# A change to a kernel

A Trainium2 kernel in raw Bass for eight cores. Each change is traced through the code before it is run; then its result is given, and at the end why.

## The inputs

From the reference program:

~~~python
kernel_name = 'mk_prb_d1_jaxref_1024_09bb2d'
def setup_inputs(seed: int = 0):
    np.random.seed(seed)
    _w = jnp.asarray
    def _L0_attn_setup():
        import jax, jax.numpy as jnp
        from jax import lax
        import numpy as np
        import math
        EMBED_DIM = 1024
        NUM_HEADS = 16
        REDUCTION = 2
        key = jax.random.key(seed)
        ks = jax.random.split(key, 11)
        B, N, C = (2, 4096, EMBED_DIM)
        s = 1.0 / math.sqrt(C)
        return {'x': jax.random.normal(ks[0], (B, N, C), jnp.float32), 'q_w': jax.random.normal(ks[1], (C, C), jnp.float32) * s, 'q_b': jax.random.normal(ks[2], (C,), jnp.float32) * s, 'k_w': jax.random.normal(ks[3], (C, C), jnp.float32) * s, 'k_b': jax.random.normal(ks[4], (C,), jnp.float32) * s, 'v_w': jax.random.normal(ks[5], (C, C), jnp.float32) * s, 'v_b': jax.random.normal(ks[6], (C,), jnp.float32) * s, 'conv_w': jax.random.normal(ks[7], (C, 1, 3), jnp.float32) * 0.5, 'conv_b': jax.random.normal(ks[8], (C,), jnp.float32) * 0.1, 'out_w': jax.random.normal(ks[9], (C, C), jnp.float32) * s, 'out_b': jax.random.normal(ks[10], (C,), jnp.float32) * s}
    _L0_attn_in = _L0_attn_setup()
    def _L0_ffn_setup():
        import jax, jax.numpy as jnp
        import numpy as np
        H = 1024
        I = 4096
        E = 4
        LN_EPS = 1e-12
        def _layer_norm(x, gamma, beta, eps=LN_EPS):
            mu = jnp.mean(x, axis=-1, keepdims=True)
            var = jnp.mean(jnp.square(x - mu), axis=-1, keepdims=True)
            return (x - mu) * jax.lax.rsqrt(var + eps) * gamma + beta
        key = jax.random.key(seed)
        ks = jax.random.split(key, 8)
        B, S = (4, 512)
        scale = 0.02
        return {'hidden_states': jax.random.normal(ks[0], (B, S, H), jnp.float32), 'W_router': jax.random.normal(ks[1], (H, E), jnp.float32) * scale, 'W1': jax.random.normal(ks[2], (E, H, I), jnp.float32) * scale, 'b1': jax.random.normal(ks[3], (E, I), jnp.float32) * scale, 'Wo': jax.random.normal(ks[4], (I, H), jnp.float32) * scale, 'bo': jax.random.normal(ks[5], (H,), jnp.float32) * scale, 'ln_gamma': jnp.ones((H,), jnp.float32), 'ln_beta': jnp.zeros((H,), jnp.float32)}
    _L0_ffn_in = _L0_ffn_setup()
    _d = {
        "L0_attn_x": _L0_attn_in["x"],
        "L0_attn_q_w": _L0_attn_in["q_w"],
        "L0_attn_q_b": _L0_attn_in["q_b"],
        "L0_attn_k_w": _L0_attn_in["k_w"],
        "L0_attn_k_b": _L0_attn_in["k_b"],
        "L0_attn_v_w": _L0_attn_in["v_w"],
        "L0_attn_v_b": _L0_attn_in["v_b"],
        "L0_attn_conv_w": _L0_attn_in["conv_w"],
        "L0_attn_conv_b": _L0_attn_in["conv_b"],
        "L0_attn_out_w": _L0_attn_in["out_w"],
        "L0_attn_out_b": _L0_attn_in["out_b"],
        "L0_ffn_W_router": _L0_ffn_in["W_router"],
        "L0_ffn_W1": _L0_ffn_in["W1"],
        "L0_ffn_b1": _L0_ffn_in["b1"],
        "L0_ffn_Wo": _L0_ffn_in["Wo"],
        "L0_ffn_bo": _L0_ffn_in["bo"],
        "L0_ffn_ln_gamma": _L0_ffn_in["ln_gamma"],
        "L0_ffn_ln_beta": _L0_ffn_in["ln_beta"],
    }
    _x0 = _d["L0_attn_x"]
    _d["L0_attn_x"] = jax.random.normal(jax.random.fold_in(jax.random.key(seed), 1), (16, 2048, 1024), dtype=_x0.dtype)
    del _x0
    return _d
~~~

## The kernel

This version passes the check below. Parts that the changes do not touch are left out, as marked.

~~~python
import numpy as np
import contextlib
import concourse.bass as bass
import concourse.mybir as mybir
from concourse.bass_utils import run_bass_kernel_spmd
F32 = mybir.dt.float32
BF16 = mybir.dt.bfloat16
I32 = mybir.dt.int32
U8 = mybir.dt.uint8
AF = mybir.ActivationFunctionType
ALU = mybir.AluOpType
AX = mybir.AxisListType
N_CORES = 8
D = 1024
CC = 8
NE = 4
NIS = 8
# ... lines 18 to 27 left out
class Emitter:
    def __init__(self):
        self.ops = {e: [] for e in ENGS}
    def emit(self, eng, fn, waits=(), incs=()):
        ws = tuple((s, v) for (s, v) in waits if v and v > 0)
# ... lines 33 to 35 left out
    def run(self, eng_name, eng):
        for fn, waits, incs in self.ops[eng_name]:
            for s, v in waits:
# ... lines 39 to 70 left out
        np.asarray(inputs["L0_attn_v_b"], np.float32),
    ], axis=0))
    d["eye"] = np.eye(128, dtype=np.float32)
    d["tri"] = f(np.triu(np.ones((128, 128), np.float32), 1))
    return d
# ... lines 76 to 81 stand in the diff
    NKC = KEYS // 128
    NQB = seq // 512
    NTOK = nb * seq
    TILE = 256
    NJ = (NTOK + NE * (TILE - 1)) // TILE
    NSL = NJ * (TILE // 128)
    NW1SLOT = 6
    NPAIR = NQB * HP
    nc = bass.Bass("TRN2", target_bir_lowering=False)
    def din(name, shape, dt=F32):
        return nc.dram_tensor(name, shape, dt, kind="ExternalInput").ap()
    def dint(name, shape, dt):
        return nc.dram_tensor(name, shape, dt, kind="Internal").ap()
    x_d = din("x", [NTOK, D])
    out_d = nc.dram_tensor("out", [NTOK, D], F32, kind="ExternalOutput").ap()
    qwT_d, kwT_d, vwT_d, owT_d = [din(n, [128, CC * D]) for n in ("qwT", "kwT", "vwT", "owT")]
# ... lines 98 to 101 left out
    b1_d = din("b1", [NE * 128, 32])
    wo_d = din("wo", [NIS, 128, 4 * D])
    rows_d = din("rows", [5, D])
    tri_d, eye_d = din("tri", [128, 128]), din("eye", [128, 128])
    scrW1 = dint("scrW1", [NE * NIS * 128, CC * 512], BF16)
# ... lines 107 to 120 stand in the diff
    sXNB = [mksem(f"sXNB{i}") for i in range(2)]
    sSTL = [mksem(f"sSTL{i}") for i in range(3)]
    sSTS = [mksem(f"sSTS{i}") for i in range(3)]
    sW1 = [mksem(f"sW1_{i}") for i in range(6)]
    sWo = [mksem(f"sWo{i}") for i in range(NIS)]
    sB1 = [mksem(f"sB1_{i}") for i in range(2)]
    sXB = [mksem(f"sXB{i}") for i in range(3)]
    sXG = [mksem(f"sXG{i}") for i in range(2)]
    sXA = [mksem(f"sXA{i}") for i in range(2)]
    sYO = [mksem(f"sYO{i}") for i in range(2)]
    sT, sSC, sV, sG = mksem("sT"), mksem("sSC"), mksem("sV"), mksem("sG")
    own = {"tensor": sT, "scalar": sSC, "vector": sV, "gpsimd": sG}
    E = Emitter()
    K = Tok()
    def op(eng, fn, waits=(), inc=True):
        E.emit(eng, fn, waits=list(waits), incs=[(own[eng], 1)] if inc else [])
        return (own[eng], own[eng].n)
    def dma(eng, fn, sem, waits=()):
        E.emit(eng, fn, waits=list(waits), incs=[(sem, 16)])
        return (sem, sem.n)
# ... lines 141 to 147 left out
    perm = sb("perm", [128, NSL], I32)
# ... lines 149 to 159 left out
    def place(name, shape, dt, off):
        with contextlib.ExitStack() as c:
            if off:
                c.enter_context(nc.sbuf_tensor("pad_" + name, [128, off], U8))
            return c.enter_context(nc.sbuf_tensor(name, shape, dt))
    def bank(name, shape, dt, at):
        with contextlib.ExitStack() as c:
            if at:
                c.enter_context(nc.psum_tensor("pad_" + name, [128, at * 512], F32))
            return c.enter_context(nc.psum_tensor(name, shape, dt))
    KB = 1024
    O_QT, O_KT, O_V, O_OW, O_QW, O_VW, O_KW, O_ROWS = [k * KB for k in (0, 32, 48, 64, 80, 96, 112, 128)]
    O_XNT = 144 * KB
# ... lines 173 to 176 left out
    O_STG = O_RC + 2 * KB
# ... lines 178 to 180 left out
    ow = place("ow", [128, CC * D], BF16, O_OW)
    qw = place("qw", [128, CC * D], BF16, O_QW)
    vw = place("vw", [128, CC * D], BF16, O_VW)
    kw = place("kw", [128, CC * D], BF16, O_KW)
    wrb = place("wrb", [128, NE, D], F32, O_KW)
    row = [place(f"row{i}", [128, D], F32, O_ROWS + i * 4 * KB) for i in range(4)]
    xnT = [place(f"xnT{i}", [128, CC, 520], BF16, O_XNT + i * 8320) for i in range(2)]
# ... lines 188 to 193 left out
    otp = [place(f"otp{i}", [128, HP, 512], BF16, O_OTP + i * 8 * KB) for i in range(2)]
    rc = place("rc", [128, 512], F32, O_RC)
    stg = [place(f"stg{i}", [128, D], F32, O_STG + i * 4 * KB) for i in range(3)]
    ps_s = [bank(f"ps_s{i}", [128, 1024], F32, 2 * i) for i in range(2)]
    ps_q = [bank(f"ps_q{i}", [128, 512], F32, i) for i in range(4)]
    ps_a = [bank(f"ps_a{i}", [128, 512], F32, 4 + 2 * i) for i in range(2)]
    ps_m = [bank(f"ps_m{i}", [128, 512], F32, 5 + 2 * i) for i in range(2)]
    ps_t = {i: bank(f"ps_t{i}", [128, CC, 128], BF16, i) for i in (5, 7)}
    m_const = None
    for dst, src in [(eye_bf, eye_d), (qb_sb, qb_d), (kb_sb, kb_d), (convw_sb, convw_d), (convb_sb, convb_d)]:
        m_const = dma("gpsimd", lambda g, d_=dst, s_=src: g.dma_start(d_[:, :], s_[:, :]), sCONST)
    op("vector", lambda v: v.memset(mhalf[:, :], -0.5))
# ... lines 206 to 213 stand in the diff
    q_last, kv_last, conv_last = {}, {}, {}
    def a_load(gt):
        s_ = ring["n"] % 4
        ring["n"] += 1
        m = dma("sync", lambda s, s_=s_: s.dma_start(row[s_][:, :], x_d[gt * 128:(gt + 1) * 128, :]),
                sX[s_], ring["free"][s_])
        tile_in[gt] = [s_, m]
    def a_stats(gt):
        s_, m = tile_in[gt]
        for h in range(2):
            m2 = op("vector", lambda v, h_=h: v.bn_stats(
                lst[:, s_, 6 * h_:6 * h_ + 6], row[s_][:, h_ * 512:(h_ + 1) * 512]), [m])
        m = op("vector", lambda v: v.bn_aggr(lmv[:, s_, :], lst[:, s_, :]), [m2])
        m = op("vector", lambda v: v.tensor_scalar(
            lrs[:, s_, 0:1], lmv[:, s_, 1:2], LN1_EPS, None, op0=ALU.add), [m])
        m = op("gpsimd", lambda g: g.tensor_tensor(
            lrs[:, s_, 1:2], lrs[:, s_, 0:1], mhalf[:, 0:1], op=ALU.pow), [m])
        tile_in[gt].append(m)
    def a_norm(gt):
        s_, _, m = tile_in[gt]
        x2 = gt % 2
        m = op("vector", lambda v: v.tensor_scalar(
            lrs[:, s_, 2:3], lmv[:, s_, 0:1], lrs[:, s_, 1:2], -1.0, op0=ALU.mult, op1=ALU.mult), [m])
        m1 = op("scalar", lambda s: s.activation(
            row[s_][:, :], row[s_][:, :], AF.Identity, bias=lrs[:, s_, 2:3], scale=lrs[:, s_, 1:2]), [m])
        xn_at[gt] = dma("sync", lambda s: s.dma_start(xn_d[gt * 128:(gt + 1) * 128, :], row[s_][:, :]),
                        sXN[s_], [m1])
        m2 = op("scalar", lambda s: s.copy(xnb[x2][:, :], row[s_][:, :]), [m1] + ring["xnb"][x2])
        xnb_at[gt] = dma("sync", lambda s: s.dma_start(xnb_d[gt * 128:(gt + 1) * 128, :], xnb[x2][:, :]),
                         sXNB[x2], [m2])
        ring["free"][s_] = [xn_at[gt], m2]
        tile_in[gt].append(m2)
    def a_transpose(gt, at):
        b, t = divmod(gt, NT)
        blk, q = t // 4, t % 4
        x2, dst = gt % 2, xnT[(t // 4) % 2]
        gb = b * NQB + blk
        m2 = tile_in[gt][3]
        for cc in range(CC):
            m = op("tensor", lambda t_, c=cc: t_.transpose(
                ps_t[at][:, c, :], xnb[x2][:, c * 128:(c + 1) * 128], eye_bf[:, :]),
                ([m2, m_const] + K.bank[at]) if cc == 0 else [], inc=cc == CC - 1)
        ring["xnb"][x2] = [m, xnb_at[gt]]
        w = [m]
        if gb >= 2:
            w.append(q_last[gb - 2])
        me = op("vector", lambda v: v.tensor_copy(dst[:, :, 8 + q * 128:8 + (q + 1) * 128], ps_t[at][:, :, :]), w)
        K.bank[at] = [me]
        if q == 0 and blk == 0:
            op("vector", lambda v: v.memset(dst[:, :, 7:8], 0.0), w)
        if q == 3:
            xnt_at[gb] = me
            if blk < NQB - 1:
                w = [me]
                if gb >= 1:
                    w.append(q_last[gb - 1])
                op("vector", lambda v: v.tensor_copy(
                    xnT[(blk + 1) % 2][:, :, 7:8], dst[:, :, 519:520]), w)
    qev, kev, vev = {}, {}, {}
    s_last, pv_last = {}, {}
    qr = [0]
    def acc_bank():
        r = qr[0] % 4
        qr[0] += 1
        return r
    xd_free = [[], []]
    conv_m = {}
    def conv(b, blk, cc):
        x = xnT[blk % 2]
        i = cc % 2
        gb = b * NQB + blk
        w = [xnt_at[gb], m_const]
        if cc == 0:
            w = w + xd_free[blk % 2] + ([pv_last[b - 1]] if b else [])
        m = op("vector", lambda v: v.tensor_scalar(
            ctmp[2 * i][:, :], x[:, cc, 7:518:2], convw_sb[:, 3 * cc:3 * cc + 1], convb_sb[:, cc:cc + 1],
            op0=ALU.mult, op1=ALU.add), w)
        m = op("vector", lambda v: v.scalar_tensor_tensor(
            ctmp[2 * i + 1][:, :], x[:, cc, 8:519:2], convw_sb[:, 3 * cc + 1:3 * cc + 2], ctmp[2 * i][:, :],
            op0=ALU.mult, op1=ALU.add), [m])
        conv_m[gb] = op("vector", lambda v: v.scalar_tensor_tensor(
            xd[blk % 2][:, cc, :], x[:, cc, 9:520:2], convw_sb[:, 3 * cc + 2:3 * cc + 3], ctmp[2 * i + 1][:, :],
            op0=ALU.mult, op1=ALU.add), [m])
    def q_group(b, blk, oc):
        gb = b * NQB + blk
        r = acc_bank()
        for cc in range(CC):
            m = op("tensor", lambda t, c=cc: t.matmul(
                ps_q[r][:, :], qw[:, c * D + oc * 128:c * D + (oc + 1) * 128], xnT[blk % 2][:, c, 8:520],
                start=(c == 0), stop=(c == CC - 1)),
                ([W["q"], xnt_at[gb]] + K.bank[r]) if cc == 0 else [], inc=cc == CC - 1)
        q_last[gb] = m
        w = [m, m_const] + ([s_last[(b - 1, blk)]] if b else [])
        qev[(b, blk)] = op("scalar", lambda s: s.activation(
            qT[:, blk, oc, :], ps_q[r][:, :], AF.Identity, bias=qb_sb[:, oc:oc + 1]), w)
        K.bank[r] = [qev[(b, blk)]]
    def k_group(b, blk, oc):
        gb = b * NQB + blk
        r = acc_bank()
        for cc in range(CC):
            m = op("tensor", lambda t, c=cc: t.matmul(
                ps_q[r][:, 0:256], kw[:, c * D + oc * 128:c * D + (oc + 1) * 128], xd[blk % 2][:, c, :],
                start=(c == 0), stop=(c == CC - 1)),
                ([W["k"], conv_m[gb]] + K.bank[r]) if cc == 0 else [], inc=cc == CC - 1)
        kv_last["k", gb] = m
        w = [m, m_const] + ([s_last[(b - 1, NQB - 1)]] if b else [])
        kev[(b, blk)] = op("scalar", lambda s: s.activation(
            kT[:, oc, blk * 256:(blk + 1) * 256], ps_q[r][:, 0:256], AF.Identity, bias=kb_sb[:, oc:oc + 1]), w)
        K.bank[r] = [kev[(b, blk)]]
    def v_group(b, blk, kt, oh):
        gb = b * NQB + blk
        r = acc_bank()
        for cc in range(CC):
            m = op("tensor", lambda t, c=cc: t.matmul(
                ps_q[r][:, :], xd[blk % 2][:, c, kt * 128:(kt + 1) * 128],
                vw[:, c * D + oh * 512:c * D + (oh + 1) * 512], start=(c == 0), stop=(c == CC - 1)),
                ([W["v"], conv_m[gb]] + K.bank[r]) if cc == 0 else [], inc=cc == CC - 1)
        kv_last["v", gb] = m
        xd_free[blk % 2] = [m]
        w = [m, W["vb"]] + ([pv_last[b - 1]] if b else [])
        vev[(b, blk)] = op("vector", lambda v: v.tensor_tensor(
# ... lines 335 to 376 stand in the diff
                    accum_out=lg[:, t_ * NE + e_:t_ * NE + e_ + 1]), [m, W["wr"], q_last[(b + 1) * NQB - 1], (sV, sV.n)])
                ring["free"][s_] = [me]
                yield True
        K.router = me
        for e in range(NE):
            dst = masks_all[:, b * NT * NE + e:(b + 1) * NT * NE:NE]
            first = True
            for j in range(NE):
# ... lines 385 to 387 left out
                to = dst if first else mtmp[:, :]
# ... lines 389 to 394 left out
        K.masks = m
    cast = {"n": 0}
    stn = [0]
    stg_free = [[], [], []]
    out_x = {}
    otp_at, op_last = {}, {}
    def load_out_x(gt):
        s_ = stn[0] % 3
        stn[0] += 1
        out_x[gt] = (s_, dma("sync", lambda s: s.dma_start(stg[s_][:, :], x_d[gt * 128:(gt + 1) * 128, :]),
                             sSTL[s_], stg_free[s_]))
    def out_unit(b, qb, u, si):
        tt, oh = divmod(u, 2)
        gt = b * NT + qb * 4 + tt
        for oc in range(CC):
            m = op("tensor", lambda t, o=oc: t.matmul(
                ps_a[si][:, :], otp[qb % 2][:, o, tt * 128:(tt + 1) * 128],
                ow[:, o * D + oh * 512:o * D + (oh + 1) * 512], start=(o == 0), stop=(o == CC - 1)),
                ([otp_at[(b, qb)], W["o"]] + K.bank[4 + 2 * si]) if oc == 0 else [], inc=oc == CC - 1)
        op_last[(b, qb)] = m
        s_, mx = out_x[gt]
        m = op("vector", lambda v: v.tensor_tensor(
            stg[s_][:, oh * 512:(oh + 1) * 512], ps_a[si][:, :], stg[s_][:, oh * 512:(oh + 1) * 512], op=ALU.add),
# ... lines 418 to 432 stand in the diff
            w = [e_at[g - 2]] if g >= 2 else K.bank[2 * (g % 2)] + K.bank[2 * (g % 2) + 1]
            if hp == 0 and kc == 0:
                w = w + [qev[(b, qb)]]
            if g < NKC:
                w = w + [kev[(b, kc // 2)]]
            for h in range(2):
                m = op("tensor", lambda t, h_=h: t.matmul(
                    ps_s[g % 2][:, h_ * 512:(h_ + 1) * 512],
                    kT[64 * h_:64 * (h_ + 1), hp, kc * 128:(kc + 1) * 128],
                    qT[64 * h_:64 * (h_ + 1), qb, hp, :], start=True, stop=True), w if h == 0 else [], inc=h == 1)
# ... lines 443 to 452 left out
        def values(g):
            P, kc = divmod(g, NKC)
# ... lines 455 to 466 left out
            for h in range(2):
                m = op("tensor", lambda t, h_=h: t.matmul(
                    ps_m[si][64 * h_:64 * (h_ + 1), :], ones64[:, :],
                    pbuf[g % 4][:, h_ * 512:(h_ + 1) * 512], start=(kc == 0), stop=(kc == NKC - 1)),
                    inc=h == 1)
# ... lines 472 to 489 left out
        for g in range(NG):
            P, kc = divmod(g, NKC)
            qb, hp = divmod(P, HP)
            if kc == 0 and cast["n"] < NE * NIS and (P % 4 < 3 if b == 0 else P % 2 == 0):
                cast["n"] += 1
                dma("gpsimd", lambda g_, p_=cast["n"] - 1: g_.dma_start(
                    scrW1[p_ * 128:(p_ + 1) * 128, :], w1_d[p_, :, :]), sCAST, [(sT, sT.n)])
            expo(g)
            if g + 2 < NG:
# ... lines 499 to 510 stand in the diff
        at = [O_XNT]
        def rsb(name, shape, dt=F32):
            t = place("rt_" + name, shape, dt, at[0])
            at[0] += (shape[1] * 4 + 31) // 32 * 32
            return t
        tri = rsb("tri", [128, 128])
        onesf = rsb("ones", [128, 128])
        pre = rsb("pre", [128, NM])
        cum = [rsb(f"cum{i}", [128, NM]) for i in range(2)]
        tot = rsb("tot", [128, NM])
        cnt = rsb("cnt", [128, 4 * NE])
# ... lines 522 to 547 stand in the diff
        op("tensor", lambda t: t.matmul(pp[:, 0, :], tri[:, :], masks_all[:, :], start=True, stop=True),
           [m_tri, K.masks, m_fill] + K.bank[a], inc=False)
        m_pt = op("tensor", lambda t: t.matmul(pp[:, 1, :], onesf[:, :], masks_all[:, :], start=True, stop=True))
        dve(lambda v: v.tensor_copy(pre[:, :], pp[:, 0, :]), [m_pt])
        K.bank[a] = [dve(lambda v: v.tensor_copy(tot[:, :], pp[:, 1, :]))]
        dve(lambda v: v.tensor_copy(cum[0][:, :], tot[:, :]))
        yield "sum"
        cur, sh = 0, 1
        while sh < NTT:
# ... lines 557 to 563 left out
        inc = cum[cur]
# ... lines 565 to 583 left out
        K.texp = dve(lambda v: v.tensor_copy(texp[:, :], jf[:, NJ:2 * NJ]))
        yield "texp"
        dve(lambda v: v.tensor_scalar(cnt[:, 3 * NE:4 * NE], cnt[:, 2 * NE:3 * NE], float(TILE), None, op0=ALU.mult))
        dve(lambda v: v.tensor_tensor(pre[:, :], pre[:, :], inc[:, :], op=ALU.add))
        dve(lambda v: v.tensor_tensor(pre[:, :], pre[:, :], tot[:, :], op=ALU.subtract))
        for e in range(NE):
            dve(lambda v, e_=e: v.tensor_scalar(
                pre[:, e_:NM:NE], pre[:, e_:NM:NE], cnt[:, 3 * NE + e_:3 * NE + e_ + 1], None, op0=ALU.add))
        dve(lambda v: v.tensor_tensor(pre[:, :], pre[:, :], masks_all[:, :], op=ALU.mult))
        dve(lambda v: v.tensor_reduce(posf[:, 0:NTT], pre.rearrange("p (t e) -> p t e", e=NE), axis=AX.X, op=ALU.add))
        yield "slot"
        dve(lambda v: v.tensor_copy(posi[:, 0:NTT], posf[:, 0:NTT]))
        dve(lambda v: v.tensor_scalar(posi[:, NTT:2 * NTT], posi[:, 0:NTT], 7, None, op0=ALU.arith_shift_right))
# ... lines 597 to 611 stand in the diff
    xb = place("ff_xb", [128, 3, 2, D], BF16, O_ROWS)
    xg = place("ff_xg", [128, 2, CC, TILE], BF16, O_XNT)
    it = place("ff_it", [128, 3, 4, TILE], BF16, O_XNT + 8 * KB)
    yb = place("ff_yb", [128, 2, 2, D], F32, O_OW)
    xr = place("ff_xr", [128, 2, 2, D], F32, O_OTP)
    xa = place("ff_xa", [128, 2, D], F32, O_P)
    gam, bet, bo = [place("ff_" + n, [128, D], F32, O_STG + i * 4 * KB) for i, n in enumerate(("gam", "bet", "bo"))]
    pu = [bank(f"ff_pu{i}", [128, 2, TILE], F32, i) for i in range(3)]
    ptr = bank("ff_pt", [128, CC, 128], BF16, 3)
    py = bank("ff_py", [128, 4, 512], F32, 4)
    def row_bc(i):
        return rows_d[i:i + 1, :].broadcast_to([128, D])
    M = {}
    def ffn_rows():
        free = [t for f in stg_free for t in f]
        for dst, i in ((gam, 0), (bet, 1), (bo, 3)):
# ... lines 628 to 630 left out
    u_done, d_done, t_done = {}, {}, {}
    tev, gel, yev, xr_free, xa_free, rs = {}, {}, {}, {}, {}, {}
# ... lines 633 to 636 left out
    def by_expert(s, table, base, rows, step):
# ... lines 638 to 640 left out
        at = s.snap(q, donate=True, min_val=base, max_val=(NE - 1) * step + base)
        view = table[0:rows, :]
        return q, bass.AP(tensor=view.tensor, offset=at, ap=view.ap)
    def dyn_load(s, dst, table, base, step):
        q, src = by_expert(s, table, base, 128, step)
# ... lines 646 to 652 left out
    def load_w1(k):
        j, i = divmod(k, NIS)
        sl = k % NW1SLOT
        if i == 0:
            E.emit("sync", lambda s, j_=j: read_expert(s, j_), waits=[K.texp] if j == 0 else [])
            E.emit("sync", lambda s, j_=j: dyn_load(
                s, b1t[:, j_ % 2, :].bitcast(U8), b1_d.bitcast(U8), 0, 128 * 128),
                waits=[gel[(j - 2, NIS - 1, 1)]] if j >= 2 else [], incs=[(sB1[j % 2], 16)])
            b1_ld[j] = (sB1[j % 2], sB1[j % 2].n)
        E.emit("sync", lambda s, i_=i, sl_=sl: dyn_load(
            s, w1[:, sl_, :].bitcast(U8), scrW1.bitcast(U8), i_ * 128 * CC * 1024, NIS * 128 * CC * 1024),
            waits=[u_done[divmod(k - NW1SLOT, NIS)]] if k >= NW1SLOT else [
                (sCAST, sCAST.n), (q_last[nb * NQB - 1], kv_last["v", nb * NQB - 1], K.router)[k // 2]],
            incs=[(sW1[sl], 16)])
        w1_ld[k] = (sW1[sl], sW1[sl].n)
    def gather_x(j):
        for a in range(2):
            E.emit("gpsimd", lambda g, j_=j, a_=a: g.indirect_dma_start(
                xr[:, j_ % 2, a_, :], None, xn_d[:, :],
                bass.IndirectOffsetOnAxis(perm[:, 2 * j_ + a_:2 * j_ + a_ + 1], 0)),
                waits=[xr_free[(j - 2, a)]] if j >= 2 else [op_last[(nb - 1, NQB - 1)]], incs=[(sXG[j % 2], 16)])
        xr_ld[j] = (sXG[j % 2], sXG[j % 2].n)
    def gather_a(j, a):
        w = [xa_free[(j - 1, a)]] if j >= 1 else [M["bet"]] + [(q, q.n) for q in sSTS]
        E.emit("gpsimd", lambda g, j_=j, a_=a: g.indirect_dma_start(
            xa[:, a_, :], None, xa_d[:, :],
            bass.IndirectOffsetOnAxis(perm[:, 2 * j_ + a_:2 * j_ + a_ + 1], 0)),
            waits=w, incs=[(sXA[a], 16)])
        xa_ld[(j, a)] = (sXA[a], sXA[a].n)
    def gather_b(j):
        for a in range(2):
# ... lines 684 to 690 stand in the diff
        w = w + K.bank[3]
        for cc in range(CC):
            E.emit("tensor", lambda t, j_=j, a_=a, c=cc: t.transpose(
                ptr[:, c, :], xb[:, j_ % 3, a_, c * 128:(c + 1) * 128], eye_bf[:, :]),
                waits=w if cc == 0 else [], incs=[(sT, 1)] if cc == CC - 1 else [])
        t_done[(j, a)] = (sT, sT.n)
        w = [t_done[(j, a)]]
        if j >= 2:
            w.append(u_done[(j - 2, NIS - 1)])
        E.emit("vector", lambda v, j_=j, a_=a: v.tensor_copy(
            xg[:, j_ % 2, :, a_ * 128:(a_ + 1) * 128], ptr[:, :, :]), waits=w, incs=[(sV, 1)])
        tev[(j, a)] = (sV, sV.n)
        K.bank[3] = [tev[(j, a)]]
    def up(j, i):
        k = j * NIS + i
        for h in range(2):
# ... lines 707 to 710 left out
            for q in range(2):
                ic = 2 * h + q
                for cc in range(CC):
                    E.emit("tensor", lambda t, r_=r, q_=q, ic_=ic, c=cc, j_=j, sl=k % NW1SLOT: t.matmul(
                        pu[r_][:, q_, :], w1[:, sl, c * 512 + ic_ * 128:c * 512 + (ic_ + 1) * 128],
                        xg[:, j_ % 2, c, :], start=(c == 0), stop=(c == CC - 1)),
                        waits=w if (q == 0 and cc == 0) else [],
                        incs=[(sT, 1)] if (q == 1 and cc == CC - 1) else [])
            m = (sT, sT.n)
            u_done[(j, i)] = m
            for q in range(2):
# ... lines 722 to 727 left out
                E.emit("scalar", lambda s, r_=r, q_=q, ic_=ic, i_=i, j_=j, k_=k: s.activation(
                    it[:, k_ % 3, ic_, :], pu[r_][:, q_, :], AF.Gelu,
                    bias=b1t[:, j_ % 2, i_ * 4 + ic_:i_ * 4 + ic_ + 1]),
                    waits=w, incs=[(sSC, 1)] if q == 1 else [])
# ... lines 732 to 735 left out
    def down(j, i):
        k = j * NIS + i
        for a in range(2):
            for oh in range(2):
                for ic in range(4):
                    w = []
                    if a == 0 and oh == 0 and ic == 0:
                        w = [gel[(j, i, 1)]]
                        if j == 0:
                            w.append(wo_ld[i])
                    if i == 0 and ic == 0:
                        w = w + ([yev[(j - 1, a, oh)]] if j else K.bank[4 + 2 * a + oh])
                    E.emit("tensor", lambda t, a_=a, o=oh, ic_=ic, i_=i, k_=k: t.matmul(
                        py[:, 2 * a_ + o, :], it[:, k_ % 3, ic_, a_ * 128:(a_ + 1) * 128],
                        wo[:, i_, ic_ * D + o * 512:ic_ * D + (o + 1) * 512],
                        start=(i_ == 0 and ic_ == 0), stop=(i_ == NIS - 1 and ic_ == 3)),
                        waits=w, incs=[(sT, 1)] if (a == 1 and oh == 1 and ic == 3) else [])
        d_done[(j, i)] = (sT, sT.n)
    def finish(j):
        p = j % 2
        def v1(fn, waits=()):
            E.emit("vector", fn, waits=waits, incs=[(sV, 1)])
# ... lines 758 to 766 left out
        for a in range(2):
# ... lines 768 to 776 left out
            E.emit("gpsimd", lambda g, a_=a: g.tensor_tensor(
                rsd[:, 2 + a_:3 + a_], rsd[:, a_:a_ + 1], mhalf[:, a_:a_ + 1], op=ALU.pow),
                waits=[m], incs=[(sG, 1)])
            rs[a] = (sG, sG.n)
        for a in range(2):
# ... lines 782 to 788 left out
            E.emit("gpsimd", lambda g, y_=y, j_=j, a_=a: g.indirect_dma_start(
                out_d[:, :], bass.IndirectOffsetOnAxis(perm[:, 2 * j_ + a_:2 * j_ + a_ + 1], 0), y_, None,
                bounds_check=NTOK - 1, oob_is_err=False), waits=[m], incs=[(sYO[p], 16)])
# ... lines 792 to 797 left out
    def load_wo(i):
        w = s_last[(nb - 1, 2 if i < 3 else 3)] if i < 6 else pv_last[nb - 1]
        wo_ld[i] = dma("gpsimd", lambda g: g.dma_start(wo[:, i, :], wo_d[i, :, :]), sWo[i], [w])
    def ffn(tail):
        for a in range(2):
            transpose_x(0, a)
# ... lines 804 to 813 stand in the diff
                        gather_b(3)
                        for j_ in range(2):
                            gather_x(j_)
                            gather_a(0, j_)
# ... lines 818 to 824 stand in the diff
                if i == 6 and j + 4 < NJ:
# ... lines 826 to 841 stand in the diff
        if P >= NPAIR - 4:
            gt = NT + P - (NPAIR - 4)
            if kc == 1:
                a_stats(gt)
            elif kc == 4:
# ... lines 847 to 863 stand in the diff
                M["rt"] = True
                for j in range(3):
                    gather_b(j)
                for i in range(3):
                    if P >= 3 * HP:
                        load_wo(i)
        elif "rt" in M and "w1" not in M and P >= 3 * HP:
            M["w1"] = True
# ... lines 872 to 878 left out
    E.emit("sync", None, waits=[(sYO[0], sYO[0].n), (sYO[1], sYO[1].n)])
# ... lines 880 to 905 left out
~~~

## The check

Each version is built for the chip and then run in the instruction-level simulator with its race detector on. The run must end, and the outputs must be finite and agree with the reference within bounds. A version can fail by a data race, a semaphore race, a deadlock, NaN or inf, wrong values, a read of memory that it has not written, or a refusal by the build. The simulator fills memory that was never written with NaN and refuses most reads of bytes that still belong to an earlier tile.

## Change 1, to the kernel above

~~~diff
--- before.py
+++ after.py
@@ -76,6 +76,7 @@
 class Tok:
     def __init__(self):
         self.bank = {i: [] for i in range(8)}
+        self.store = []
 def build_nc(seq=2048, nb=2, debug=False):
     NT = seq // 128
     KEYS = seq // 2
@@ -107,14 +108,12 @@
     xn_d = dint("xn_d", [NTOK + 128, D], F32)
     xnb_d = dint("xnb_d", [NTOK + 128, D], BF16)
     xa_d = dint("xa_d", [NTOK + 128, D], F32)
-    perm_d = dint("perm_d", [NSL * 128, 1], I32)
     st = contextlib.ExitStack()
     def sb(name, shape, dt):
         return st.enter_context(nc.sbuf_tensor(name, shape, dt))
     def mksem(name):
         return Sem(st.enter_context(nc.semaphore(name)), name)
-    sCONST, sCAST, sROW, sPERM = [mksem(n) for n in ("sCONST", "sCAST", "sROW", "sPERM")]
-    sRT, sRT2, sRT3 = [mksem(n) for n in ("sRT", "sRT2", "sRT3")]
+    sCONST, sCAST, sROW, sRT, sRT2 = [mksem(n) for n in ("sCONST", "sCAST", "sROW", "sRT", "sRT2")]
     sWQ, sWK, sWV, sWO, sWR, sVB = [mksem(n) for n in ("sWQ", "sWK", "sWV", "sWO", "sWR", "sVB")]
     sX = [mksem(f"sX{i}") for i in range(4)]
     sXN = [mksem(f"sXN{i}") for i in range(4)]
@@ -206,8 +205,7 @@
     m_ones = op("vector", lambda v: v.memset(ones64[:, :], 1.0))
     def load_w(dst, src, sem, waits=()):
         return dma("gpsimd", lambda g: g.dma_start(dst[:, :], src[:, :]), sem, waits)
-    W = {"q": load_w(qw, qwT_d, sWQ), "k": load_w(kw, kwT_d, sWK),
-         "v": load_w(vw, vwT_d, sWV), "o": load_w(ow, owT_d, sWO)}
+    W = {}
     ring = {"n": 0, "free": [[], [], [], []], "xnb": [[], []]}
     tile_in = {}
     xn_at, xnb_at, xnt_at = {}, {}, {}
@@ -335,42 +333,37 @@
             v_sb[:, 2 * blk + kt, oh * 512:(oh + 1) * 512], ps_q[r][:, :],
             vb_bc[:, oh * 512:(oh + 1) * 512], op=ALU.add), w)
         K.bank[r] = [vev[(b, blk)]]
-    def project(b, tail):
+    def project(b, order, todo):
         W["vb"] = dma("sync", lambda s: s.dma_start(vb_bc[:, :], rows_d[4:5, :].broadcast_to([128, D])), sVB,
                       [pv_last[b - 1]] if b else [])
-        for blk in range(NQB):
-            nxt = [b * NT + 4 * (blk + 1) + t for t in range(4)] if blk + 1 < NQB else []
-            todo = {}
-            def at(g, fn):
-                todo.setdefault(g, []).append(fn)
-            for c in range(CC):
-                at(c, lambda c_=c: conv(b, blk, c_))
-            for t, gt in enumerate(nxt):
-                at((0, 1, 2, 3)[t], lambda g_=gt: a_load(g_))
-                at((2, 6, 9, 11)[t], lambda g_=gt: a_stats(g_))
-                at((6, 9, 13, 15)[t], lambda g_=gt: a_norm(g_))
-                at((8, 12, 16, 18)[t], lambda g_=gt, t_=t: a_transpose(g_, (5, 7)[t_ % 2]))
-            if blk == 0:
-                for u, fn in enumerate(tail):
-                    at(1 + u, fn)
-            groups = [lambda o=oc: q_group(b, blk, o) for oc in range(CC)]
-            groups += [lambda o=oc: k_group(b, blk, o) for oc in range(CC)]
-            groups += [lambda k=kt, o=oh: v_group(b, blk, k, o) for kt in range(2) for oh in range(2)]
-            for g, grp in enumerate(groups):
-                for fn in todo.get(g, []):
+        for kind, blk in order:
+            for i in range(4 if kind == "v" else 8):
+                for fn in todo.get((kind, blk, i), []):
                     fn()
-                grp()
+                if kind == "q":
+                    q_group(b, blk, i)
+                elif kind == "k":
+                    k_group(b, blk, i)
+                else:
+                    v_group(b, blk, i // 2, i % 2)
         for e in range(NE):
             W["wr"] = dma("sync", lambda s, e_=e: s.dma_start(
                 wrb[:, e_, :], wr_d[e_:e_ + 1, :].broadcast_to([128, D])), sWR,
                 [kv_last["k", b * NQB + NQB - 1]])
     def router(b):
-        for t in range(NT):
-            gt = b * NT + t
+        got = {}
+        def fetch(t):
             s_ = ring["n"] % 4
             ring["n"] += 1
-            m = dma("sync", lambda s, s_=s_, g_=gt: s.dma_start(row[s_][:, :], xn_d[g_ * 128:(g_ + 1) * 128, :]),
-                    sX[s_], ring["free"][s_] + [xn_at[gt]])
+            gt = b * NT + t
+            got[t] = (s_, dma("sync", lambda s: s.dma_start(row[s_][:, :], xn_d[gt * 128:(gt + 1) * 128, :]),
+                              sX[s_], ring["free"][s_] + [xn_at[gt]]))
+        for t in range(3):
+            fetch(t)
+        for t in range(NT):
+            if t + 3 < NT:
+                fetch(t + 3)
+            s_, m = got[t]
             for e in range(NE):
                 me = op("vector", lambda v, s_=s_, e_=e, t_=t: v.scalar_tensor_tensor(
                     dump[:, :], row[s_][:, :], 1.0, wrb[:, e_, :], op0=ALU.mult, op1=ALU.mult,
@@ -418,15 +411,19 @@
             [m, mx])
         K.bank[4 + 2 * si] = [m]
         if oh == 1:
-            st_ = dma("sync", lambda s: s.dma_start(xa_d[gt * 128:(gt + 1) * 128, :], stg[s_][:, :]), sSTS[s_], [m])
-            stg_free[s_] = [st_]
-            if gt + 2 < (b + 1) * NT:
-                load_out_x(gt + 2)
+            K.store.append((b, gt, s_, m))
+    def flush_stores():
+        for b, gt, s_, m in K.store:
+            stg_free[s_] = [dma("sync", lambda s, g_=gt, s_=s_: s.dma_start(
+                xa_d[g_ * 128:(g_ + 1) * 128, :], stg[s_][:, :]), sSTS[s_], [m])]
+            if gt + 3 < (b + 1) * NT:
+                load_out_x(gt + 3)
+        K.store = []
     def attention(b, side):
         NG = NPAIR * NKC
         s_at, e_at, pv_at = {}, {}, {}
-        load_out_x(b * NT)
-        load_out_x(b * NT + 1)
+        for t in range(3):
+            load_out_x(b * NT + t)
         def scores(g):
             P, kc = divmod(g, NKC)
             qb, hp = divmod(P, HP)
@@ -499,12 +496,18 @@
                 scores(g + 2)
             if kc == 5 and qb >= 1:
                 out_unit(b, qb - 1, hp, (P + 1) % 2)
+            if kc == 1:
+                flush_stores()
             side(P, kc)
             values(g)
         for i in range(4):
             K.bank[i] = [e_at[NG - 1]]
     def out_tail(b):
-        return [lambda u_=u: out_unit(b, NQB - 1, u_, u_ % 2) for u in range(2 * 4)]
+        def unit(u):
+            out_unit(b, NQB - 1, u, u % 2)
+            if u % 2 == 0 or u == 7:
+                flush_stores()
+        return [lambda u_=u: unit(u_) for u in range(2 * 4)]
     def route():
         NTT = nb * NT
         NM = NTT * NE
@@ -522,26 +525,31 @@
         cnti = rsb("cnti", [128, NE], I32)
         posf = rsb("posf", [128, 4 * NTT])
         posi = rsb("posi", [128, 2 * NTT], I32)
-        tok = rsb("tok", [128, NTT], I32)
-        fill = rsb("fill", [128, NSL], I32)
+        ioti = rsb("ioti", [128, 128], I32)
+        iota = rsb("iota", [128, 128])
+        tokc = rsb("tokc", [128, 2])
+        slot = rsb("slot", [128, 3 * NSL])
         jio = rsb("jio", [1, NJ], I32)
         jf = rsb("jf", [1, 3 * NJ])
         zero = place("rt_zero", [128, D], F32, O_XNT + 12416)
+        ohl = place("rt_ohl", [128, NTT, 128], BF16, O_ROWS)
+        ohr = place("rt_ohr", [128, NTT, 3, NSL], BF16, O_ROWS + 8 * KB)
         def dve(fn, waits=()):
             return op("vector", fn, list(waits) + [(sV, sV.n)])
         m0 = q_last[nb * NQB - 1]
         m_tri = dma("sync", lambda s: s.dma_start(tri[:, :], tri_d[:, :]), sRT, [m0, (sV, sV.n)])
-        m_tok = op("gpsimd", lambda g: g.iota(tok[:, :], [[128, NTT]], base=0, channel_multiplier=1),
-                   [m0, (sV, sV.n)])
+        m_io = op("gpsimd", lambda g: g.iota(ioti[:, :], [[1, 128]], base=0, channel_multiplier=0),
+                  [m0, (sV, sV.n)])
         m_jio = op("gpsimd", lambda g: g.iota(jio[:, :], [[1, NJ]], base=0, channel_multiplier=0))
+        m_pio = op("gpsimd", lambda g: g.iota(posi[:, 0:1], [[1, 1]], base=0, channel_multiplier=1))
         dve(lambda v: v.memset(onesf[:, :], 1.0), [m0])
-        dve(lambda v: v.memset(fill[:, :], NTOK))
+        dve(lambda v: v.tensor_copy(iota[:, :], ioti[:, :]), [m_io])
+        dve(lambda v: v.tensor_copy(tokc[:, 0:1], posi[:, 0:1]), [m_pio])
         m_fill = dve(lambda v: v.memset(zero[:, :], 0.0))
-        for dst, src in [(perm_d.rearrange("(p t) o -> p (t o)", p=128), fill[:, :]),
-                         (xn_d[NTOK:NTOK + 128, :], zero[:, :]),
+        for dst, src in [(xn_d[NTOK:NTOK + 128, :], zero[:, :]),
                          (xa_d[NTOK:NTOK + 128, :], zero[:, :]),
                          (xnb_d[NTOK:NTOK + 128, :], zero[:, 0:D // 2].bitcast(BF16))]:
-            m_filled = dma("sync", lambda s, d_=dst, s_=src: s.dma_start(d_, s_), sRT2, [m_fill])
+            K.pads = dma("sync", lambda s, d_=dst, s_=src: s.dma_start(d_, s_), sRT2, [m_fill])
         yield "prep"
         a = K.at
         pp = bank("rt_ps", [128, 2, NM], F32, a)
@@ -597,15 +605,38 @@
         dve(lambda v: v.tensor_copy(posf[:, NTT:2 * NTT], posi[:, NTT:2 * NTT]))
         dve(lambda v: v.tensor_scalar(posf[:, 2 * NTT:3 * NTT], posf[:, NTT:2 * NTT], -128.0, None, op0=ALU.mult))
         dve(lambda v: v.tensor_tensor(posf[:, 2 * NTT:3 * NTT], posf[:, 2 * NTT:3 * NTT], posf[:, 0:NTT], op=ALU.add))
-        dve(lambda v: v.tensor_scalar(posf[:, 2 * NTT:3 * NTT], posf[:, 2 * NTT:3 * NTT], float(NSL), None, op0=ALU.mult))
-        dve(lambda v: v.tensor_tensor(posf[:, 2 * NTT:3 * NTT], posf[:, 2 * NTT:3 * NTT], posf[:, NTT:2 * NTT], op=ALU.add))
-        m_adr = dve(lambda v: v.tensor_copy(posi[:, 0:NTT], posf[:, 2 * NTT:3 * NTT]))
+        lo, hi = posf[:, 2 * NTT:3 * NTT], posf[:, NTT:2 * NTT]
+        def over(ap, n, m):
+            return ap.rearrange("p (t o) -> p t o", o=1).broadcast_to([128, n, m])
+        def under(ap, n, m):
+            return ap.rearrange("p (o t) -> p o t", o=1).broadcast_to([128, n, m])
+        yield "slot"
+        H = NTT // 2
+        dve(lambda v: v.tensor_tensor(
+            ohr[:, :, 2, :], over(hi, NTT, NSL), under(iota[:, 0:NSL], NTT, NSL), op=ALU.is_equal), [K.router])
+        dve(lambda v: v.tensor_scalar(ohr[:, :, 1, :], ohr[:, :, 2, :], tokc[:, 0:1], None, op0=ALU.mult))
+        yield "right"
+        dve(lambda v: v.tensor_tensor(
+            ohr[:, :, 0, :], ohr[:, :, 2, :], over(iota[:, 0:NTT], NTT, NSL), op=ALU.mult))
+        dve(lambda v: v.tensor_tensor(
+            ohl[:, 0:H, :], over(lo[:, 0:H], H, 128), under(iota[:, :], H, 128), op=ALU.is_equal))
+        yield "left"
+        m_oh = dve(lambda v: v.tensor_tensor(
+            ohl[:, H:NTT, :], over(lo[:, H:NTT], H, 128), under(iota[:, :], H, 128), op=ALU.is_equal))
+        yield "left"
+        a = K.at
+        pq = bank("rt_pq", [128, 3 * NSL], F32, a)
         for t in range(NTT):
-            m = dma("gpsimd", lambda g, t_=t: g.indirect_dma_start(
-                perm_d[:, :], bass.IndirectOffsetOnAxis(posi[:, t_:t_ + 1], 0), tok[:, t_:t_ + 1], None),
-                sRT3, [m_adr, m_tok, m_filled] if t == 0 else [])
-        K.perm = dma("gpsimd", lambda g: g.dma_start(
-            perm[:, :], perm_d.rearrange("(p t) o -> p (t o)", p=128)), sPERM, [m])
+            m = op("tensor", lambda t_, k=t: t_.matmul(
+                pq[:, :], ohl[:, k, :], ohr[:, k, :, :].rearrange("p a s -> p (a s)"),
+                start=(k == 0), stop=(k == NTT - 1)), [m_oh] + K.bank[a] if t == 0 else [], inc=t == NTT - 1)
+        K.bank[a] = [dve(lambda v: v.tensor_copy(slot[:, :], pq[:, :]), [m])]
+        dve(lambda v: v.scalar_tensor_tensor(
+            slot[:, 0:NSL], slot[:, 0:NSL], 128.0, slot[:, NSL:2 * NSL], op0=ALU.mult, op1=ALU.add))
+        dve(lambda v: v.tensor_scalar(
+            slot[:, 2 * NSL:3 * NSL], slot[:, 2 * NSL:3 * NSL], -float(NTOK), float(NTOK), op0=ALU.mult, op1=ALU.add))
+        dve(lambda v: v.tensor_tensor(slot[:, 0:NSL], slot[:, 0:NSL], slot[:, 2 * NSL:3 * NSL], op=ALU.add))
+        K.perm = dve(lambda v: v.tensor_copy(perm[:, :], slot[:, 0:NSL]))
         yield "perm"
     wo = place("ff_wo", [128, NIS, 4 * D], BF16, O_QT)
     w1 = place("ff_w1", [128, NW1SLOT, CC * 512], BF16, O_QW)
@@ -684,7 +715,7 @@
             E.emit("gpsimd", lambda g, j_=j, a_=a: g.indirect_dma_start(
                 xb[:, j_ % 3, a_, :], None, xnb_d[:, :],
                 bass.IndirectOffsetOnAxis(perm[:, 2 * j_ + a_:2 * j_ + a_ + 1], 0)),
-                waits=[t_done[(j - 3, a)]] if j >= 3 else [K.perm, K.router] + [(q, q.n) for q in sXNB + sXN], incs=[(sXB[j % 3], 16)])
+                waits=[t_done[(j - 3, a)]] if j >= 3 else [K.perm, K.pads] + [(q, q.n) for q in sXNB + sXN], incs=[(sXB[j % 3], 16)])
         xb_ld[j] = (sXB[j % 3], sXB[j % 3].n)
     def transpose_x(j, a):
         w = [xb_ld[j]]
@@ -804,10 +835,10 @@
         for j in range(NJ):
             for i in range(NIS):
                 up(j, i)
-                if j == 0 and i < 2:
-                    for fn in tail[4 * i:4 * i + 4]:
+                if j == 0 and i < 3:
+                    for fn in tail[3 * i:3 * i + 3]:
                         fn()
-                    if i == 1:
+                    if i == 2:
                         ffn_rows()
                         for i_ in range(3, NIS):
                             load_wo(i_)
@@ -818,7 +849,10 @@
                 if i == 0 and j >= 1:
                     down(j - 1, NIS - 1)
                     finish(j - 1)
-                elif i >= 1:
+                elif i == 2 and j == 0:
+                    down(0, 0)
+                    down(0, 1)
+                elif i >= 2 or i >= 1 and j >= 1:
                     down(j, i - 1)
                 if i in (4, 6) and j + 1 < NJ:
                     transpose_x(j + 1, (i - 4) // 2)
@@ -826,16 +860,43 @@
                     gather_b(j + 4)
         down(NJ - 1, NIS - 1)
         finish(NJ - 1)
+    def later(todo, at, fn):
+        todo.setdefault(at, []).append(fn)
     for t in range(4):
         a_load(t)
-    for t in range(4):
+    W["q"] = load_w(qw, qwT_d, sWQ)
+    for t in range(8):
         a_stats(t)
         a_norm(t)
-        a_transpose(t, (5, 7)[t % 2])
-    project(0, [])
+        if t < 4:
+            a_transpose(t, (5, 7)[t % 2])
+            a_load(t + 4)
+    W["k"] = load_w(kw, kwT_d, sWK, [W["q"]])
+    todo = {}
+    for t in range(4):
+        later(todo, ("q", 0, 2 * t + 1), lambda t_=t: a_transpose(4 + t_, (5, 7)[t_ % 2]))
+        later(todo, ("q", 1, t), lambda t_=t: a_load(8 + t_))
+        later(todo, ("q", 1, 4 + t), lambda t_=t: a_stats(8 + t_))
+        later(todo, ("k", 0, 2 * t), lambda t_=t: a_norm(8 + t_))
+        later(todo, (("k", 1, 0), ("k", 1, 3), ("k", 1, 6), ("v", 1, 1))[t],
+              lambda t_=t: a_transpose(8 + t_, (5, 7)[t_ % 2]))
+        later(todo, ("k", 1, 2 * t), lambda t_=t: a_load(12 + t_))
+        later(todo, ("q", 2, 2 * t), lambda t_=t: a_stats(12 + t_))
+        later(todo, ("q", 2, 2 * t + 1), lambda t_=t: a_norm(12 + t_))
+        later(todo, (("k", 2, 1), ("k", 2, 4), ("k", 2, 7), ("v", 2, 1))[t],
+              lambda t_=t: a_transpose(12 + t_, (5, 7)[t_ % 2]))
+    for c in range(CC):
+        for blk, at in ((0, ("q", 0, c)), (1, ("k", 0, c)), (2, ("q", 2, c)), (3, ("q", 3, c))):
+            later(todo, at, lambda b_=blk, c_=c: conv(0, b_, c_))
+    def next_w(name, dst, src, sem, after):
+        W[name] = load_w(dst, src, sem, [W[after]])
+    later(todo, ("q", 1, 0), lambda: next_w("v", vw, vwT_d, sWV, "k"))
+    later(todo, ("k", 1, 0), lambda: next_w("o", ow, owT_d, sWO, "v"))
+    project(0, [("q", 0), ("q", 1), ("k", 0), ("v", 0), ("k", 1), ("v", 1),
+                ("q", 2), ("k", 2), ("v", 2), ("q", 3), ("k", 3), ("v", 3)], todo)
     r0 = router(0)
     def side0(P, kc):
-        if kc in (1, 2, 3) and "k1" not in M and not next(r0, False):
+        if kc in (2, 3, 6) and "k1" not in M and not next(r0, False):
             M["k1"] = W["k"] = load_w(kw, kwT_d, sWK, [K.router])
             for t in range(4):
                 a_load(NT + t)
@@ -847,17 +908,33 @@
                 a_norm(gt)
             elif kc == 6:
                 a_transpose(gt, 5 + 2 * ((P + 1) % 2))
+                a_load(gt + 4)
     attention(0, side0)
-    project(1, out_tail(0))
+    todo = {}
+    for blk in range(NQB):
+        groups = [("q", blk, g) for g in range(8)] + [("k", blk, g) for g in range(8)] + [("v", blk, g) for g in range(4)]
+        for c in range(CC):
+            later(todo, groups[c], lambda b_=blk, c_=c: conv(1, b_, c_))
+        for t in range(4):
+            gt = NT + 4 * (blk + 1) + t
+            if blk < NQB - 1:
+                later(todo, groups[(2, 6, 9, 11)[t]], lambda g_=gt: a_stats(g_))
+                later(todo, groups[(6, 9, 13, 15)[t]], lambda g_=gt: a_norm(g_))
+                later(todo, groups[(8, 12, 16, 18)[t]], lambda g_=gt, t_=t: a_transpose(g_, (5, 7)[t_ % 2]))
+            if blk < NQB - 2:
+                later(todo, groups[(8, 12, 16, 18)[t]], lambda g_=gt: a_load(g_ + 4))
+    for u, fn in enumerate(out_tail(0)):
+        later(todo, ("q", 0, u + 1) if u < 7 else ("k", 0, 0), fn)
+    project(1, [(k, blk) for blk in range(NQB) for k in "qkv"], todo)
     r1, rt = router(1), route()
     def side1(P, kc):
         K.at = 5 + 2 * ((P + 1) % 2)
         if P == 0 and kc == 2:
             next(rt)
-        elif kc in (1, 2, 3, 4) and "r1" not in M:
+        elif kc in (2, 3, 6) and "r1" not in M:
             if not next(r1, False):
                 M["r1"] = True
-        elif "r1" in M and "rt" not in M and (kc == 6 or "rs" in M and kc in (1, 2, 3)):
+        elif "r1" in M and "rt" not in M and (kc == 6 or "rs" in M and kc in (2, 3, 4)):
             M["rs"] = True
             step = next(rt)
             if step == "perm":
~~~

### Trace

1. The hunks in order.
   - `Tok` gains `store`. `perm_d`, `sPERM` and `sRT3` go.
   - `W` starts empty, and the weight loads move into the prologue and `todo`.
   - `project` takes `order` and `todo`. `router` prefetches three rows over the 4-slot ring.
   - `out_unit` queues its store in `K.store`, and `flush_stores` issues it. Three `stg` loads lead instead of two.
   - `route` replaces the scatter through DRAM by one-hot matrices `ohl` and `ohr` at `O_ROWS` and matmuls into `pq`; `perm` is then written by the vector engine.
   - `gather_b` waits `K.pads` in place of `K.router`. The `ffn` tail is spread over three `up` steps.
   - The prologue runs `a_stats` and `a_norm` for eight tiles but `a_transpose` for four. `todo` holds the remaining transposes, loads and convs. `side0` and `side1` use other `kc` values.

2. Route, sizes. NTOK = 4096, NJ = 5116 // 256 = 19, NSL = 38, NTT = 32.
   - `ohl` is 32·128·2 = 8192 bytes at `O_ROWS`. `ohr` is 32·3·38·2 = 7296 bytes at `O_ROWS + 8 KB`. Both lie inside the 16 KB of the four `row` slots.
   - The printed `rt_` tiles come to about 5.8 KB, well below `zero` at +12416, which ends at 16512 inside the 16640 bytes of `xnT`.
   - `pq` is 114 fp32, 456 bytes, within one bank.

3. Route, values. Does the one-hot product give the old permutation? The old address was `lo*NSL + hi`, which is row lo and column hi. The product sums `ohl[p,t,lo]` times {t, p, 1} at column hi. Then `slot*128 + ...` gives 128t + p, and empty slots get 4096·(1 − 0) = 4096, the old fill value. The factors t ≤ 31 and p ≤ 127 are exact in bf16. The values agree.

4. Route, order.
   - The first `ohr` write waits `K.router`, so the row reads are over, and the `dve` chain carries that order to `ohl`.
   - `xb` overwrites the one-hots only after `K.perm`, which follows the copy of `pq` and so the matmuls.
   - `posi[:, 0:1]` from the gpsimd iota is read after `m_pio`, and overwritten later in the vector chain.
   - `K.pads` covers all three DMAs on `sRT2` (48). Later gathers sit behind `gather_b` on the gpsimd queue. These close.

5. Prologue, rows. `a_load(0..3)` fills slots 0 to 3. The loop calls `a_load(t + 4)` for t < 4, after `a_norm(t)` has set `ring["free"][s_] = [xn_at[gt], m2]`. So tile 4 in slot 0 waits for the store and copy of tile 0, and rows 4 to 7 are present before `a_stats(4..7)`. The row ring holds.

6. Prologue, `xnb`. `x2 = gt % 2` is unchanged, so there are two buffers. Is each one released before its next write? The write is `s.copy(xnb[x2][:, :], row[s_][:, :])` with waits `[m1] + ring["xnb"][x2]`. That list is set only inside `a_transpose`, as `ring["xnb"][x2] = [m, xnb_at[gt]]`. By hand:
   - t = 0, 1: writes with an empty list; the transposes set list 0 to [transpose 0, store 0] and list 1 to [transpose 1, store 1].
   - t = 2, 3: these wait on those lists, then transposes 2 and 3 replace them.
   - t = 4: copies tile 4 into `xnb[0]` after transpose 2 and store 2. The store to `xnb_d` is issued on sync. No transpose is emitted, as `if t < 4` is false, so list 0 stays [transpose 2, store 2].
   - t = 5: the same with `xnb[1]` and list 1 from tile 3.
   - t = 6: copies tile 6 into `xnb[0]` again, waiting only `m1` of tile 6 and list 0, still tile 2's. Nothing waits for store 4 (`sXNB[0]` ≥ 48) or for transpose 4.
   - t = 7: the same for `xnb[1]` against tile 5.

7. Could another edge order store 4 before copy 6? `m1` of tile 6 depends on its statistics and on `a_load(6)`, which waits `xn_at[2]` and `m2` of tile 2. Neither leads to `xnb_at[4]`. Both stores go through the sync queue, but queue order there is not completion; the Trainium skill's DMA page says only the full completion count shows that a transfer has finished. Scalar copy 6 is therefore unordered with the DMA read of `xnb[0]` by store 4.

8. Transpose 4 is emitted later, at `("q", 0, 1)`. It waits `m2 = tile_in[4][3]` and `K.bank`, and reads `xnb[0]` on the tensor queue behind q group 0, which waits `W["q"]` and `xnt_at[0]`. Copy 6 on scalar waits for none of that, so the two are unordered as well. If copy 6 wins, transpose 4 delivers tile 6's rows as block 1's first tile: finite and wrong. Transposes 5 and 7 repeat this on `xnb[1]`.

9. Semaphores as a consequence. Stores 4 and 6 both raise `sXNB[0]` (to 48 and 64) with no wait between them, so a later wait for 48, as in `a_norm(8)` through the list, could be met by a mix of their increments. That wait comes after the collision of step 6.

10. Remaining places.
   - `todo` at ("q", 1, 4..7) does statistics 8 to 11, and ("k", 0, 0/2/4/6) does norms 8 to 11, again all four before transposes at ("k", 1, 0) and later. Norm 10 thus overwrites `xnb[0]` before transpose 8: the same fault.
   - For tiles 12 to 15 the norms at ("q", 2, 1..7) precede the transposes at ("k", 2, 1) and after: the same again.
   - In `project(1)`, norm at group 6 and transpose at 8, norm at 9 and transpose at 12, norms at 13 and 15 against transposes at 16 and 18, leave two outstanding at most; that part holds.
   - `flush_stores` sets `stg_free` before `load_out_x(gt + 3)` reuses the same slot of three, so that holds.

11. Weighing. The route rewrite closes. The eight-tile prologue over a two-slot `xnb` leaves copy 6 unordered with store 4's read and with transpose 4's read of the same SBUF bytes. The missing edge does not depend on timing, and it is met before any semaphore mix or any comparison of values. The forecast is a data race on `xnb[0]`; wrong values would follow it.

Verdict before the run: it fails with a data race (chance of passing: 4 in 100).

### Result

The version failed with a data race.

~~~text
RaceCondition: Single-core race (core 0)
WRITE(xnb0) without proper synchronization with prior op READ(xnb0) that updates sXNB0 to 48, but this WRITE only waited on sXNB0 >= 32. The prior op is SDMA packets on HWDGE queue of SP (qSPDynamicHW) engines 0,1,2,3,4,5,6,7,8,9,10,11,12,13,14,15 (#17 on engine 0).
Prior Instruction I-81 :  SP DMACopy out=[dt.bfloat16@xnb_d_set+524288:[[1024, 128], [1, 1024]]] in=[dt.bfloat16@xnb0_set:[[1024, 128], [1, 1024]]] queue=qSPDynamicHW mode=Copy oob_is_err=True cce_op=AluOpType.bypass single_packet=False ant_dge_precooked=True  update:S[sXNB0]+=16
Current Instruction I-1449 : ACT TensorCopy out=[dt.bfloat16@xnb0_set:[[1024, 128], [1, 1024]]] in=[dt.float32@row2_set:[[1024, 128], [1, 1024]]]  update:S[sSC]++1
~~~

## Trying a fix

Step 6 found this fault. The read is tile 4's store of `xnb[0]`, which raises `sXNB0` to 48; the write is tile 6's copy from `row2`, which waits only for tile 2's 32. Step 10 names the repeats at tiles 8 to 15. Each norm needs the transpose two tiles earlier emitted first.

~~~diff
--- before.py
+++ after.py
@@ -868,5 +868,6 @@
     for t in range(8):
         a_stats(t)
-        a_norm(t)
+        if t < 6:
+            a_norm(t)
         if t < 4:
             a_transpose(t, (5, 7)[t % 2])
@@ -874,18 +875,20 @@
     W["k"] = load_w(kw, kwT_d, sWK, [W["q"]])
     todo = {}
+    for t in range(2):
+        later(todo, ("q", 0, 2 * t + 2), lambda t_=t: a_norm(6 + t_))
     for t in range(4):
         later(todo, ("q", 0, 2 * t + 1), lambda t_=t: a_transpose(4 + t_, (5, 7)[t_ % 2]))
         later(todo, ("q", 1, t), lambda t_=t: a_load(8 + t_))
         later(todo, ("q", 1, 4 + t), lambda t_=t: a_stats(8 + t_))
-        later(todo, ("k", 0, 2 * t), lambda t_=t: a_norm(8 + t_))
+        later(todo, (("k", 0, 0), ("k", 0, 2), ("k", 1, 1), ("k", 1, 4))[t], lambda t_=t: a_norm(8 + t_))
         later(todo, (("k", 1, 0), ("k", 1, 3), ("k", 1, 6), ("v", 1, 1))[t],
               lambda t_=t: a_transpose(8 + t_, (5, 7)[t_ % 2]))
         later(todo, ("k", 1, 2 * t), lambda t_=t: a_load(12 + t_))
         later(todo, ("q", 2, 2 * t), lambda t_=t: a_stats(12 + t_))
-        later(todo, ("q", 2, 2 * t + 1), lambda t_=t: a_norm(12 + t_))
+        later(todo, (("q", 2, 1), ("q", 2, 3), ("k", 2, 2), ("k", 2, 5))[t], lambda t_=t: a_norm(12 + t_))
         later(todo, (("k", 2, 1), ("k", 2, 4), ("k", 2, 7), ("v", 2, 1))[t],
               lambda t_=t: a_transpose(12 + t_, (5, 7)[t_ % 2]))
     for c in range(CC):
-        for blk, at in ((0, ("q", 0, c)), (1, ("k", 0, c)), (2, ("q", 2, c)), (3, ("q", 3, c))):
+        for blk, at in ((0, ("q", 0, min(c, 6))), (1, ("k", 0, c)), (2, ("q", 2, c)), (3, ("q", 3, c))):
             later(todo, at, lambda b_=blk, c_=c: conv(0, b_, c_))
     def next_w(name, dst, src, sem, after):
~~~

Norms 6, 7, 10, 11, 14 and 15 now follow transposes 4, 5, 8, 9, 12 and 13, so each copy waits for its buffer's newest reads. Loads 14 and 15 still follow norms 10 and 11. The last edit cures a hidden fault: transpose 7 wrote column 7 of `xnT[0]` before `conv(0, 0, 7)` read it. No wait names a later operation, so deadlock is unlikely. The rewritten route, never run, is the main risk. Chance of passing: 77 in 100.

The patched version passed the check.

The run confirms that the patched program passes the check; it was not run on a chip. The patch cures the race by moving the norms, not by adding waits, and gives up part of the run-ahead: norms 6, 7, 10, 11, 14 and 15 are emitted later, while the eight prologue statistics stay. No run tested the hunk that moves `conv(0, 0, 7)` alone, so its need follows only from the code. No printed place remains to mend.

## Why change 1 failed

The deciding rule comes from the code: only `a_transpose` refreshes the list that the scalar copy waits for, so two buffers allow two tiles normalised but not transposed. The earlier kernel transposed each prologue tile at once and kept `project` within two.

A chip could go wrong too: the Trainium skill's overview page says engines synchronise only through semaphores, so tile 6 could overwrite bytes that store 4 or transpose 4 still has to read (not run).

The trace in hindsight. The forecast before the run was right, and step 6 decided it.

Step 9 is false: "a later wait for 48, as in a_norm(8)". Transpose 6, at `("q", 0, 5)`, sets the list to store 6 before `a_norm(8)` at `("k", 0, 0)`, so that wait is 64, which needs all four stores.

Step 8 overstates "waits for none of that". Through `m1`, copy 6 waits on `sV` past `xnt_at[0]`, but not for q group 0 or transpose 4, so the two remain unordered. Its last sentence names one transpose too many: on `xnb[1]` only transpose 5 is exposed, to copy 7, while transpose 7 waits for copy 7 and reads its own tile.

The unordered transpose 4 of step 8 and the later norms of step 10 follow from the code; no run showed them alone, and the patched version has neither.

The trace missed that transpose 7 at `("q", 0, 7)` rewrites column 7 of `xnT[0]` before `conv(0, 0, 7)` reads it. That would give one key position of channel chunk 7 a wrong left neighbour. No run showed this; the patched version emits that conv first.

To carry over. When a change lets a producer run further ahead of its consumer, count the items outstanding against the buffers, and check that the free list is refreshed before each reuse is emitted.
